# A change to a kernel

A Trainium2 kernel in Tile for eight cores. Each change is traced through the code before it is run; then its result is given, and at the end why.

## The reference

~~~python
import numpy as np
import jax
import jax.numpy as jnp
def _softmax(x, axis=-1):
    return jax.nn.softmax(x, axis=axis)
def _gelu(x):
    return jax.nn.gelu(x, approximate=True)
def _silu(x):
    return jax.nn.silu(x)
def _sigmoid(x):
    return jax.nn.sigmoid(x)
def _layernorm(x, axis=-1, eps=1e-05):
    m = jnp.mean(x, axis=axis, keepdims=True)
    v = jnp.var(x, axis=axis, keepdims=True)
    return (x - m) / jnp.sqrt(v + eps)
def _scatter_add(tgt, idx, src, axis=0):
    return tgt.at[idx].add(src)
def _segment_sum(src, seg, n):
    return jax.ops.segment_sum(src, seg, n)
kernel_name = 'mk_xattn_ffn_d1_seqx_r4_8832a4'
def setup_float32(seed: int=0):
    np.random.seed(seed)
    _w = jnp.asarray
    def _rec_inputs():
        import jax
        import jax.numpy as jnp
        _rk = jax.random.key(0)
        x = -0.0002928 + 1 * jax.random.normal(jax.random.fold_in(_rk, 1), (16, 128, 256), jnp.float32)
        _lenS = 128 - jax.random.randint(jax.random.fold_in(_rk, 7), (16,), 0, max(1, 128 // 4) + 1, jnp.int32)
        _lenS2 = 128 - jax.random.randint(jax.random.fold_in(_rk, 8), (16,), 0, max(1, 128 // 4) + 1, jnp.int32)
        _ctx_1024P = jax.random.normal(jax.random.fold_in(_rk, 11), (16, 16, 256), jnp.float32)
        _ctx_1024c = jax.random.dirichlet(jax.random.fold_in(_rk, 511), 0.3 * jnp.ones((16,), jnp.float32), (16, 128))
        _ctx_1024t = jnp.einsum('bsk,bkd->bsd', _ctx_1024c, _ctx_1024P)
        _ctx_1024t = _ctx_1024t * jax.lax.rsqrt(jnp.mean(jnp.square(_ctx_1024t)) + 1e-12) * 0.953939
        ctx_1024 = -1.39393e-06 + 0.999914 * (_ctx_1024t + 0.3 * jax.random.normal(jax.random.fold_in(_rk, 611), (16, 128, 256), jnp.float32))
        return (x, ctx_1024)
    x, ctx_1024 = _rec_inputs()
    def _L0_xattn_setup():
        import jax, jax.numpy as jnp
        import numpy as np
        D_MODEL = 256
        H = 16
        D_K = D_MODEL // H
        key = jax.random.key(0)
        ks = jax.random.split(key, 11)
        B, S = (2, 512)
        scale = 1.0 / np.sqrt(D_MODEL)
        inp = {'q': jax.random.normal(ks[0], (B, S, D_MODEL), jnp.float32), 'k': jax.random.normal(ks[1], (B, S, D_MODEL), jnp.float32), 'v': jax.random.normal(ks[2], (B, S, D_MODEL), jnp.float32), 'w_q': jax.random.normal(ks[3], (D_MODEL, D_MODEL), jnp.float32) * scale, 'b_q': jnp.zeros((D_MODEL,), jnp.float32), 'w_k': jax.random.normal(ks[4], (D_MODEL, D_MODEL), jnp.float32) * scale, 'b_k': jnp.zeros((D_MODEL,), jnp.float32), 'w_v': jax.random.normal(ks[5], (D_MODEL, D_MODEL), jnp.float32) * scale, 'b_v': jnp.zeros((D_MODEL,), jnp.float32), 'w_o': jax.random.normal(ks[6], (D_MODEL, D_MODEL), jnp.float32) * scale, 'b_o': jnp.zeros((D_MODEL,), jnp.float32)}
        return inp
    _L0_xattn_all = _L0_xattn_setup()
    _L0_xattn_in = {k: v for k, v in _L0_xattn_all.items() if k in ('w_q', 'b_q', 'w_k', 'b_k', 'w_v', 'b_v', 'w_o', 'b_o')}
    del _L0_xattn_all
    def _L0_ffn_setup():
        import jax, jax.numpy as jnp
        import numpy as np
        import math
        BETA = 0.9
        THRESHOLD = 1.0
        NUM_STEPS = 5
        ALPHA = 2.0
        @jax.custom_vjp
        def spike_fn(u):
            return (u > 0).astype(u.dtype)
        def _spike_fwd(u):
            return (spike_fn(u), u)
        def _spike_bwd(u, g):
            s = jnp.pi / 2.0 * ALPHA * u
            return (g * (ALPHA / 2.0) / (1.0 + s * s),)
        spike_fn.defvjp(_spike_fwd, _spike_bwd)
        key = jax.random.key(0)
        k1, k2, k3 = jax.random.split(key, 3)
        n_embd = 256
        x = jax.random.normal(k1, (4, 512, n_embd), dtype=jnp.float32)
        W_fc = jax.random.normal(k2, (4 * n_embd, n_embd), dtype=jnp.float32) / math.sqrt(n_embd)
        W_proj = jax.random.normal(k3, (n_embd, 4 * n_embd), dtype=jnp.float32) / math.sqrt(4 * n_embd)
        return {'x': x, 'W_fc': W_fc, 'W_proj': W_proj}
    _L0_ffn_all = _L0_ffn_setup()
    _L0_ffn_in = {k: v for k, v in _L0_ffn_all.items() if k in ('W_fc', 'W_proj')}
    del _L0_ffn_all
    return {'x': x, 'ctx_1024': ctx_1024, 'L0_xattn_w_q': _L0_xattn_in['w_q'], 'L0_xattn_b_q': _L0_xattn_in['b_q'], 'L0_xattn_w_k': _L0_xattn_in['w_k'], 'L0_xattn_b_k': _L0_xattn_in['b_k'], 'L0_xattn_w_v': _L0_xattn_in['w_v'], 'L0_xattn_b_v': _L0_xattn_in['b_v'], 'L0_xattn_w_o': _L0_xattn_in['w_o'], 'L0_xattn_b_o': _L0_xattn_in['b_o'], 'L0_ffn_W_fc': _L0_ffn_in['W_fc'], 'L0_ffn_W_proj': _L0_ffn_in['W_proj']}
def reference_float32(x, ctx_1024, L0_xattn_w_q, L0_xattn_b_q, L0_xattn_w_k, L0_xattn_b_k, L0_xattn_w_v, L0_xattn_b_v, L0_xattn_w_o, L0_xattn_b_o, L0_ffn_W_fc, L0_ffn_W_proj):
    import jax
    import jax.numpy as jnp
    def _L0_xattn_ref(q, k, v, w_q, b_q, w_k, b_k, w_v, b_v, w_o, b_o):
        import jax, jax.numpy as jnp
        import numpy as np
        D_MODEL = 256
        H = 16
        D_K = D_MODEL // H
        B, S, _ = q.shape
        def proj(x, w, b):
            y = x @ w.T + b
            return y.reshape(B, S, H, D_K).transpose(0, 2, 1, 3)
        Q = proj(q, w_q, b_q)
        K = proj(k, w_k, b_k)
        V = proj(v, w_v, b_v)
        scores = jnp.einsum('bhsd,bhtd->bhst', Q, K) / jnp.sqrt(jnp.float32(D_K))
        attn = jax.nn.softmax(scores, axis=-1)
        out = jnp.einsum('bhst,bhtd->bhsd', attn, V)
        out = out.transpose(0, 2, 1, 3).reshape(B, S, H * D_K)
        return out @ w_o.T + b_o
    def _L0_ffn_ref(x, W_fc, W_proj):
        import jax, jax.numpy as jnp
        import numpy as np
        import math
        BETA = 0.9
        THRESHOLD = 1.0
        NUM_STEPS = 5
        ALPHA = 2.0
        @jax.custom_vjp
        def spike_fn(u):
            return (u > 0).astype(u.dtype)
        def _spike_fwd(u):
            return (spike_fn(u), u)
        def _spike_bwd(u, g):
            s = jnp.pi / 2.0 * ALPHA * u
            return (g * (ALPHA / 2.0) / (1.0 + s * s),)
        spike_fn.defvjp(_spike_fwd, _spike_bwd)
        h = jnp.square(jax.nn.relu(jnp.einsum('bsd,fd->bsf', x, W_fc)))
        y = jnp.einsum('bsf,df->bsd', h, W_proj)
        def step(mem, _):
            reset = jax.lax.stop_gradient(spike_fn(mem - THRESHOLD))
            mem_new = BETA * mem + y - reset * THRESHOLD
            spk = spike_fn(mem_new - THRESHOLD)
            return (mem_new, spk)
        mem0 = jnp.zeros_like(y)
        _, spks = jax.lax.scan(step, mem0, None, length=NUM_STEPS)
        return jnp.sum(spks, axis=0) / NUM_STEPS
    x = x + _L0_xattn_ref(_layernorm(x, axis=-1), ctx_1024, ctx_1024, L0_xattn_w_q, L0_xattn_b_q, L0_xattn_w_k, L0_xattn_b_k, L0_xattn_w_v, L0_xattn_b_v, L0_xattn_w_o, L0_xattn_b_o)
    x = x + _L0_ffn_ref(_layernorm(x, axis=-1), L0_ffn_W_fc, L0_ffn_W_proj)
    return x
_drawn_inputs = setup_float32
def setup_float32(seed=0):
    import zlib
    import numpy as np
    out = dict(_drawn_inputs(seed))
    spreads = {'L0_xattn_b_q': (0.0, 0.289),
     'L0_xattn_b_k': (0.0, 0.8),
     'L0_xattn_b_v': (0.0, 0.1),
     'L0_xattn_b_o': (0.0, 0.1)}
    factors = {}
    for name, (base, spread) in spreads.items():
        noise = np.random.default_rng([zlib.crc32(name.encode()), seed]).standard_normal(out[name].shape)
        drawn = base * np.exp(spread * noise) if base else spread * noise
        out[name] = jnp.asarray(drawn.astype(out[name].dtype))
    for name, factor in factors.items():
        out[name] = (out[name] * factor).astype(out[name].dtype)
    return out
def setup_inputs():
    return {k: jnp.asarray(v).astype(jnp.bfloat16) for k, v in setup_float32(0).items()}
def reference(**inputs):
    out = reference_float32(**{k: v.astype(jnp.float32) for k, v in inputs.items()})
    return jax.tree.map(lambda v: v.astype(jnp.bfloat16), out)
~~~

## The kernel

This version passes the check below.

~~~python
from contextlib import ExitStack
import concourse.tile as tile
from concourse import bass, mybir
from concourse.libnrt import (
    PhysicalAddress,
    get_dma_mask_from_physical,
    logical_to_physical_core_id,
)
CORES = 8
EPS = 1e-5
ALL = ("core_a", "core_b", "hbm")
def input_shard_spec():
    return {
        "x": (ALL, None, None), "ctx_1024": (ALL, None, None),
        "L0_ffn_W_fc": (ALL, None), "L0_ffn_W_proj": (None, ALL),
    }
def lif_thresholds(beta=0.9, steps=5):
    def count(y):
        mem, n = 0.0, 0
        for _ in range(steps):
            mem = beta * mem + y - (1.0 if mem > 1.0 else 0.0)
            n += mem > 1.0
        return n
    out = []
    for k in range(1, steps + 1):
        lo, hi = 0.0, 4.0
        for _ in range(80):
            mid = 0.5 * (lo + hi)
            lo, hi = (lo, mid) if count(mid) >= k else (mid, hi)
        out.append(lo)
    return out
def kernel(tc: tile.TileContext, ins: dict, outs: list) -> None:
    nc = tc.nc
    bf, f32, i32 = mybir.dt.bfloat16, mybir.dt.float32, mybir.dt.int32
    Alu, Act = mybir.AluOpType, mybir.ActivationFunctionType
    P, D, H, F, NB = 128, 256, 16, 1024, 2
    S5 = 5.0
    out = outs[0]
    with (
        tc.sbuf_pool(name="const", bufs=1) as cp,
        tc.sbuf_pool(name="work", bufs=2) as wp,
        tc.psum_pool(name="psum", bufs=1) as ps,
    ):
        ring, taken = list(range(8)), [0]
        def bank(shape, dt=f32, at=None):
            if at is None:
                at = ring.pop(0)
                ring.append(at)
            taken[0] += 1
            return ps.tile(shape, dt, name=f"s{taken[0]}", offset=2048 * at)
        def vcopy(dst, src):
            nc.vector.tensor_copy(dst, src)
        def acopy(dst, src):
            nc.scalar.copy(dst, src)
        def mm(dst, lhsT, rhs, start=True, stop=True, **kw):
            nc.tensor.matmul(dst, lhsT=lhsT, rhs=rhs, start=start, stop=stop, **kw)
        with tc.manual_schedule(), ExitStack() as ctx_stack:
            def load(name, ap, shape):
                t = cp.tile(shape, bf, name=name)
                nc.sync.dma_start(out=t[:], in_=ap)
                return t
            def wload(n):
                return load(n, ins["L0_xattn_" + n][:, :].rearrange("(c p) d -> p c d", p=P), [P, 2, D])
            x = load("x_sb", ins["x"][:, :, :].rearrange("b s d -> s b d"), [P, NB, D])
            ctx = load("ctx_sb", ins["ctx_1024"][:, :, :].rearrange("b s d -> s b d"), [P, NB, D])
            wk, wq = wload("w_k"), wload("w_q")
            wfc = load("wfc", ins["L0_ffn_W_fc"][:, :], [P, 1, D])
            wpr = load("wpr", ins["L0_ffn_W_proj"][:, :].rearrange("(c p) f -> p c f", p=P), [P, 2, P])
            wv, wo = wload("w_v"), wload("w_o")
            WS = (176, 80)
            CS = (slice(0, WS[0]), slice(WS[0], D))
            bqk = cp.tile([P, D], bf, name="bqk")
            bvo = cp.tile([P, D], bf, name="bvo")
            def bload(eng, t, i, n):
                eng.dma_start(out=t[i:i + 1, :], in_=ins["L0_xattn_" + n][:].unsqueeze(0))
            junk = cp.tile([P, D], bf, name="junk")
            nc.vector.memset(junk[:], 0.5)
            for t in (bqk, bvo):
                nc.vector.memset(t[:].bitcast(mybir.dt.uint32), 0)
            nc.vector.memset(bvo[32:33, CS[1]], 0.5)
            ident = cp.tile([P, P], bf, name="ident")
            nc.gpsimd.memset(ident[:], 1.0)
            nc.gpsimd.affine_select(
                out=ident[:], in_=ident[:], pattern=[[1, P]], compare_op=Alu.is_equal,
                fill=0.0, base=0, channel_multiplier=-1,
            )
            pidx = cp.tile([P, 1], i32, name="pidx")
            nc.gpsimd.iota(pidx[:], pattern=[[0, 1]], base=0, channel_multiplier=1)
            bload(nc.gpsimd, bqk, 0, "b_k")
            bload(nc.gpsimd, bqk, 1, "b_q")
            bload(nc.gpsimd, bvo, 0, "b_v")
            bload(nc.gpsimd, bvo, 1, "b_o")
            def warm(n, cols=D):
                wt = bank([P, D])
                for _ in range(n):
                    mm(wt[:, :cols], junk[:, :P], junk[:, :cols])
            warm(11)
            mhalf = cp.tile([P, 1], f32, name="mhalf")
            nc.vector.memset(mhalf[:], -0.5)
            V = cp.tile([P, NB, H, 17], bf, name="V")
            nc.vector.memset(V[:, :, :, 16:17], 1.0)
            pbit = cp.tile([P, 1], i32, name="pbit")
            nc.vector.tensor_scalar(pbit[:], pidx[:], 16, None, Alu.bitwise_and)
            mask = cp.tile([P, 2], f32, name="mask")
            nc.vector.tensor_scalar(mask[:, 1:2], pbit[:], 0.25 / 16, None, Alu.mult)
            nc.vector.tensor_scalar(mask[:, 0:1], mask[:, 1:2], -1.0, 0.25, Alu.mult, Alu.add)
            cen = cp.tile([P, 2, D], bf, name="cen")
            nc.vector.memset(cen[:], -1.0 / D)
            wmine = cp.tile([P, 4, P], bf, name="wmine")
            wall = cp.tile([P, CORES, 4 * P], bf, name="wall")
            every = [cp.tile([P, CORES - 1, D], bf, name=f"every{b}") for b in range(NB)]
            cc = ctx_stack.enter_context(tc.collective(
                replica_groups=[list(range(CORES))], shared_outs=[t[:] for t in (wall, *every)], sems=1 + NB))
            stats = cp.tile([P, NB, 6], f32, name="stats")
            mv = cp.tile([P, NB, 2], f32, name="mv")
            rstd = cp.tile([P, NB], f32, name="rstd")
            xn = cp.tile([P, NB, D], bf, name="xn")
            xc = cp.tile([P, NB, D], bf, name="xc")
            for b in range(NB):
                nc.vector.bn_stats(stats[:, b, :], x[:, b, :])
                nc.vector.bn_aggr(mv[:, b, :], stats[:, b, :])
                nc.vector.tensor_scalar(rstd[:, b:b + 1], mv[:, b, 1:2], EPS, None, Alu.add)
                nc.gpsimd.tensor_tensor(rstd[:, b:b + 1], rstd[:, b:b + 1], mhalf[:], Alu.pow)
            def norm_apply(b):
                nc.vector.tensor_scalar(
                    xn[:, b, :], x[:, b, :], mv[:, b, 0:1], rstd[:, b:b + 1], Alu.subtract, Alu.mult
                )
            def center(b):
                nc.gpsimd.tensor_tensor(
                    xc[:, b, :], x[:, b, :], mv[:, b, 0:1].to_broadcast([P, D]), Alu.subtract)
            def transposed(dst, src, rs, cs, copy, at=None):
                pt = bank([P, len(cs), len(rs), P], bf, at)
                for i, c in enumerate(cs):
                    for j, r in enumerate(rs):
                        nc.tensor.transpose(pt[:, i, j, :], src[:, r, c * P:(c + 1) * P], ident[:])
                to = dst[:, cs[0]:cs[-1] + 1, rs[0] * P:(rs[-1] + 1) * P]
                if copy is None:
                    return lambda eng: eng(to, pt[:].rearrange("p c r q -> p c (r q)"))
                copy(to, pt[:].rearrange("p c r q -> p c (r q)"))
            def sq(name):
                return cp.tile([P, 2, D], bf, name=name)
            ctxT, xnT, wkT, wqT, wvT, woT, woC = (
                sq(n) for n in ("ctxT", "xnT", "wkT", "wqT", "wvT", "woT", "woC"))
            K = cp.tile([P, 2, D], bf, name="K")
            Q = cp.tile([P, 2, 2, D], bf, name="Q")
            kept = {}
            def keep(name, b, shape, dt=bf):
                if (name, b) not in kept:
                    kept[name, b] = cp.tile(shape, dt, name=f"{name}{b}")
                return kept[name, b]
            def bsl(b):
                return slice(b * P, (b + 1) * P)
            def proj(pt, wT, actT, bias, b, c):
                mm(pt, bqk[:, c * P:(c + 1) * P], pick(bias), True, False)
                for k in range(2):
                    mm(pt, wT[:, k, c * P:(c + 1) * P], actT[:, k, bsl(b)], False, k == 1)
            def kproj(b, copy):
                kt = bank([P, 2, P])
                for c in range(2):
                    proj(kt[:, c, :], wkT, ctxT, 0, b, c)
                copy(K[:, :, bsl(b)], kt[:])
            def qproj(b, c, eng):
                qt = bank([P, P])
                proj(qt[:], wqT, xnT, 1, b, c)
                if eng == "v":
                    nc.vector.tensor_tensor(
                        Q[:, c, :, bsl(b)], qt[:].unsqueeze(1).to_broadcast([P, 2, P]),
                        mask[:].unsqueeze(2).to_broadcast([P, 2, P]), Alu.mult)
                else:
                    for i in range(2):
                        nc.scalar.mul(Q[:, c, i, bsl(b)], qt[:], mask[:, i:i + 1])
            def qproj_both(b):
                qt = bank([P, 2, P])
                for c in range(2):
                    proj(qt[:, c, :], wqT, xnT, 1, b, c)
                nc.vector.tensor_tensor(
                    Q[:, :, :, bsl(b)], qt[:].unsqueeze(2).to_broadcast([P, 2, 2, P]),
                    mask[:].unsqueeze(1).unsqueeze(3).to_broadcast([P, 2, 2, P]), Alu.mult)
            E = {}
            def scores(b, j):
                sc = bank([P, 2, 2, P])
                for c in range(2):
                    mm(sc[:, c, :, :], K[32 * j:32 * j + 32, c, bsl(b)], Q[32 * j:32 * j + 32, c, :, bsl(b)],
                       tile_position=(32 * j, 0))
                e = cp.tile([P, 2, 2, P], bf, name=f"e{b}{j}")
                nc.scalar.activation(e[:], sc[:], Act.Exp)
                E[b, j] = e
            def values():
                vt = bank([P, NB, D])
                for b in range(NB):
                    mm(vt[:, b, :], pick(0), bvo[:], True, False)
                    for k in range(2):
                        mm(vt[:, b, :], ctxT[:, k, bsl(b)], wvT[:, k, :], False, k == 1)
                nc.vector.tensor_scalar(
                    V[:, :, :, 0:16], vt[:].rearrange("p b (h e) -> p b h e", e=16), S5, None, Alu.mult)
            def pick(i, n=P, of=ident):
                return of[:, i:i + 1].to_broadcast([P, n])
            theta = cp.tile([P, 5], f32, name="theta")
            theta_eps = cp.tile([P, 5], f32, name="theta_eps")
            for k, th in enumerate(lif_thresholds()):
                nc.gpsimd.memset(theta[:, k:k + 1], th)
                nc.gpsimd.memset(theta_eps[:, k:k + 1], th * EPS * S5 * S5)
            identh = cp.tile([P, P], bf, name="identh")
            nc.gpsimd.tensor_scalar(identh[:], ident[:], 0.5, None, Alu.mult)
            ident5 = cp.tile([P, P], bf, name="ident5")
            nc.gpsimd.tensor_scalar(ident5[:], ident[:], S5, None, Alu.mult)
            sel = cp.tile([P, 1], bf, name="sel")
            heads = cp.tile([P, 2, 8], bf, name="heads")
            K_SCALE, NORM_LIMIT = 1.0 / 64, 8.0
            for i, scale in enumerate((K_SCALE, 1.0)):
                nc.gpsimd.memset(heads[:, i, :], scale)
            for base, step, sign in ((0, 16, -1), (15, 16, 1)):
                nc.gpsimd.affine_select(
                    out=heads[:], in_=heads[:], pattern=[[0, 2], [sign * step, 8]], compare_op=Alu.is_ge,
                    fill=0.0, base=base, channel_multiplier=-sign,
                )
            ones = cp.tile([P, 1], bf, name="ones")
            nc.gpsimd.memset(ones[:], 1.0)
            mean_w = cp.tile([P, 1], bf, name="mean_w")
            nc.gpsimd.memset(mean_w[:], 1.0 / D)
            transposed(ctxT, ctx, (0, 1), (0, 1), acopy)
            transposed(wkT, wk, (0, 1), (0, 1), acopy)
            norm_apply(0)
            transposed(wqT, wq, (0, 1), (0, 1), vcopy)
            transposed(xnT, xn, (0,), (0, 1), vcopy)
            norm_apply(1)
            for c in range(2):
                nc.gpsimd.tensor_scalar(cen[:, c, c * P:(c + 1) * P], ident[:], -1.0 / D, None, Alu.add)
            kproj(0, acopy)
            browc = cp.tile([P, D], bf, name="browc")
            bsum = cp.tile([P, 1], f32, name="bsum")
            bmean = cp.tile([P, 1], f32, name="bmean")
            nc.vector.reduce_sum(bsum[:], bvo[:], axis=mybir.AxisListType.X)
            nc.gpsimd.tensor_scalar(bmean[:], bsum[:], 1.0 / D, None, Alu.mult)
            qproj(0, 0, "v")
            qproj(0, 1, "a")
            transposed(xnT, xn, (1,), (0, 1), vcopy)
            kproj(1, acopy)
            wmt = bank([P, 4, P], bf)
            for k in range(2):
                nc.tensor.transpose(wmt[:, k, :], wfc[:, 0, k * P:(k + 1) * P], ident[:])
                nc.tensor.transpose(wmt[:, 2 + k, :], wpr[:, k, :], ident[:])
            vcopy(wmine[:], wmt[:])
            transposed(wvT, wv, (0, 1), (0, 1), acopy)
            inc = cc.remote_dma_broadcast_einops(
                wall[:], wmine[:].rearrange("p k f -> p (k f)"), remote_sem=cc.sems[0], repeat="R p f -> S p R f")
            cc.wait_inc(cc.sems[0], inc, acquire=[wall[:]])
            center(0)
            center(1)
            nc.gpsimd.tensor_tensor(browc[:], bvo[:], bmean[:].to_broadcast([P, D]), Alu.subtract)
            nc.gpsimd.tensor_tensor(sel[:], ident5[:, 1:2], ident5[:, 32:33], Alu.add)
            bo_pick = sel[:].to_broadcast([P, P])
            sqk = cp.tile([P, 2, D], bf, name="sqk")
            sqq = cp.tile([P, 2, 2, D], bf, name="sqq")
            norms = bank([P, 2, 2, NB, 8])
            def square_q(b):
                nc.vector.tensor_tensor(sqq[:, :, :, bsl(b)], Q[:, :, :, bsl(b)], Q[:, :, :, bsl(b)], Alu.mult)
            def norms_k():
                for c in range(2):
                    for b in range(NB):
                        mm(norms[:, 0, c, b, :], sqk[:, c, bsl(b)], heads[:, 0, :])
            def norms_q(b):
                for c in range(2):
                    for i in range(2):
                        mm(norms[:, 1, c, b, :], sqq[:, c, i, bsl(b)], heads[:, 1, :], i == 0, i == 1)
            square_q(0)
            nc.vector.tensor_tensor(sqk[:], K[:], K[:], Alu.mult)
            for j in range(4):
                scores(0, j)
            qproj_both(1)
            square_q(1)
            values()
            wct = bank([P, 2, D])
            for k in range(2):
                for r in range(2):
                    mm(wct[:, k, :], wo[:, r, k * P:(k + 1) * P], cen[:, r, :], r == 0, r == 1)
            vcopy(woC[:], wct[:])
            scores(1, 0)
            scores(1, 1)
            norms_k()
            norms_q(0)
            norms_q(1)
            within = cp.tile([P, 64], bf, name="within")
            counts = cp.tile([P, 1], bf, name="counts")
            count = cp.tile([1, 1], i32, name="count")
            nc.vector.tensor_scalar(
                within[:], norms[:].rearrange("p a c b h -> p (a c b h)"), NORM_LIMIT, 0.0, Alu.is_le, Alu.add,
                accum_out=counts[:])
            count_ps = bank([1, 1])
            def safe_scores(b):
                for j in range(4):
                    sc = bank([P, 2, 2, P])
                    for c in range(2):
                        for i in range(2):
                            mm(sc[:, c, i, :], Q[32 * j:32 * j + 32, c, i, bsl(b)], K[32 * j:32 * j + 32, c, bsl(b)],
                               tile_position=(32 * j, 0))
                    top = wp.tile([P, 2, 2], f32, name="top")
                    nc.vector.reduce_max(top[:], sc[:], axis=mybir.AxisListType.X)
                    less = wp.tile([P, 2, 2, P], f32, name="less")
                    nc.vector.tensor_tensor(
                        less[:], sc[:], top[:].unsqueeze(3).to_broadcast([P, 2, 2, P]), Alu.subtract)
                    eb = wp.tile([P, 2, 2, P], bf, name="eb")
                    nc.scalar.activation(eb[:], less[:], Act.Exp)
                    et = bank([P, 2, 2, P], bf)
                    for c in range(2):
                        for i in range(2):
                            nc.tensor.transpose(et[:, c, i, :], eb[:, c, i, :], ident[:])
                    vcopy(E[b, j][:], et[:])
            fin = cp.tile([P, NB, D], bf, name="fin")
            atts, attTs, xcps, x2cs, x2s = {}, {}, {}, {}, {}
            rs, h2s, yss, inds = {}, {}, {}, {}
            def attend(b, half):
                    if half == 0:
                        atts[b] = keep("att", b, [P, 2, 2, 4, 16])
                    att = atts[b]
                    at = bank([P, 2, 4, 17])
                    for jj in range(2):
                        j = 2 * half + jj
                        for c in range(2):
                            for i in range(2):
                                mm(at[:, c, 2 * jj + i, :], E[b, j][:, c, i, :], V[:, b, 8 * c + 2 * j + i, :])
                    rec = wp.tile([P, 2, 4], f32, name="rec")
                    nc.vector.reciprocal(rec[:], at[:, :, :, 16])
                    nc.vector.tensor_tensor(
                        att[:, :, half], at[:, :, :, 0:16], rec[:].unsqueeze(3).to_broadcast([P, 2, 4, 16]), Alu.mult)
            def attend_T(b, copy):
                atp = bank([P, 2, P], bf)
                attf = atts[b][:].rearrange("p c n h e -> p (c n h e)")
                for k in range(2):
                    nc.tensor.transpose(atp[:, k, :], attf[:, k * P:(k + 1) * P], ident[:])
                attT = keep("attT", b, [P, 2, P])
                copy(attT[:], atp[:])
                attTs[b] = attT
            def center2_start(b):
                xcps[b] = [bank([P, P]) for _ in range(2)]
                for c in range(2):
                    cs = slice(c * P, (c + 1) * P)
                    mm(xcps[b][c][:], browc[:, cs], pick(1, of=ident5), True, False)
                    mm(xcps[b][c][:], xc[:, b, cs], ident5[:], False, False)
            def center2(b, copies):
                x2c = wp.tile([P, 2, P], bf, name="x2c")
                for c in range(2):
                    for k in range(2):
                        mm(xcps[b][c][:], woC[:, k, c * P:(c + 1) * P], attTs[b][:, k, :], False, k == 1)
                    copies[c](x2c[:, c, :], xcps[b][c][:])
                x2cs[b] = x2c
            def variance(b):
                sqr = wp.tile([P, 2, P], bf, name="sqr")
                nc.gpsimd.tensor_tensor(sqr[:], x2cs[b][:], x2cs[b][:], Alu.mult)
                vb = bank([P, 1])
                for c in range(2):
                    mm(vb[:], sqr[:, c, :], mean_w[:], c == 0, c == 1)
                thr = wp.tile([P, 5], f32, name="thr")
                nthr = wp.tile([P, 5], f32, name="nthr")
                nc.vector.scalar_tensor_tensor(thr[:], theta[:], vb[:], theta_eps[:], Alu.mult, Alu.add)
                nc.vector.tensor_scalar(nthr[:], thr[:], -1.0, None, Alu.mult)
                return thr, nthr
            def residual(b):
                x2s[b] = bank([P, D], at=(5, 2)[b])
                mm(x2s[b][:], bo_pick, bvo[:], True, False)
                mm(x2s[b][:], ident5[:], x[:, b, :], False, False)
                for k in range(2):
                    mm(x2s[b][:], attTs[b][:, k, :], woT[:, k, :], False, False)
            hidden_units = ((0, 3), (3, 6), (6, 8))
            def hidden(b, n, eng):
                lo, hi = hidden_units[n]
                if n == 0:
                    rs[b] = wp.tile([P, 8, P], bf, name="r")
                    h2s[b] = wp.tile([P, 8, P], bf, name="h2")
                hp = bank([P, hi - lo, P])
                for f in range(lo, hi):
                    for k in range(2):
                        mm(hp[:, f - lo, :], wall[:, f, k * P:(k + 1) * P], x2cs[b][:, k, :], k == 0, k == 1)
                if eng == "v":
                    nc.vector.tensor_scalar(rs[b][:, lo:hi, :], hp[:], 0.0, None, Alu.max)
                else:
                    nc.scalar.activation(rs[b][:, lo:hi, :], hp[:], Act.Relu)
            def square(b, n):
                lo, hi = hidden_units[n]
                nc.vector.tensor_tensor(h2s[b][:, lo:hi, :], rs[b][:, lo:hi, :], rs[b][:, lo:hi, :], Alu.mult)
            def drive(b, c):
                y = bank([P, WS[c]])
                for f in range(8):
                    mm(y[:], h2s[b][:, f, :], wall[:, f, 2 * P + CS[c].start:2 * P + CS[c].stop], f == 0, f == 7)
                yss[b, c] = y
            def spikes(b, c, thr, nthr):
                ind = inds[b, c] = wp.tile([P, 5, WS[c]], bf, name=f"ind{c}")
                if c == 0:
                    shape = [P, 5, WS[0]]
                    nc.vector.tensor_tensor(
                        ind[:], yss[b, 0][:].unsqueeze(1).to_broadcast(shape),
                        thr[:].unsqueeze(2).to_broadcast(shape), Alu.is_gt)
                else:
                    for k in range(5):
                        nc.scalar.activation(ind[:, k, :], yss[b, 1][:], Act.Sign, bias=nthr[:, k:k + 1])
            def finish(b, eng):
                for n, m in enumerate((ident, identh)):
                    for k in range(5):
                        mm(x2s[b][:, CS[n]], m[:], inds[b, n][:, k, :], False, n == 1 and k == 4)
                if eng == "v":
                    nc.vector.tensor_scalar(fin[:, b, :], x2s[b][:], 0.2, None, Alu.mult)
                else:
                    nc.scalar.activation(fin[:, b, :], x2s[b][:], Act.Copy, scale=0.2)
            attend(0, 0)
            attend(0, 1)
            scores(1, 2)
            scores(1, 3)
            mm(count_ps[:], counts[:], ones[:])
            vcopy(count[:], count_ps[:])
            for at in (2, 5):
                ring.remove(at)
            evacuate = transposed(woT, wo, (0, 1), (0, 1), None, at=2)
            warm(3)
            attend_T(0, vcopy)
            engines = [mybir.EngineType.PE, mybir.EngineType.Activation, mybir.EngineType.DVE]
            n_within = nc.values_load(count[:], engines=engines)
            with tc.If(n_within != 64 * P, preferred_fallthrough_block=False):
                for b in range(NB):
                    safe_scores(b)
                attend(0, 0)
                attend(0, 1)
                attend_T(0, vcopy)
            center2_start(0)
            center2(0, (acopy, acopy))
            attend(1, 0)
            evacuate(acopy)
            attend(1, 1)
            hidden(0, 0, "a")
            hidden(0, 1, "v")
            attend_T(1, vcopy)
            hidden(0, 2, "a")
            square(0, 0)
            center2_start(1)
            residual(0)
            square(0, 1)
            square(0, 2)
            center2(1, (acopy, acopy))
            t0 = variance(0)
            drive(0, 0)
            spikes(0, 0, *t0)
            hidden(1, 0, "a")
            hidden(1, 1, "a")
            hidden(1, 2, "a")
            drive(0, 1)
            for n in range(3):
                square(1, n)
            t1 = variance(1)
            spikes(0, 1, *t0)
            drive(1, 0)
            drive(1, 1)
            spikes(1, 0, *t1)
            spikes(1, 1, *t1)
            finish(0, "v")
            residual(1)
            finish(1, "a")
            dst = out[:, :, :].rearrange("(r b) s d -> s b r d", b=NB)
            for arm in tc.SwitchCoreId([mybir.EngineType.Pool, mybir.EngineType.SP], n=128):
                rank = arm.logical % CORES
                node = arm.logical - rank
                to = PhysicalAddress.from_phys(logical_to_physical_core_id(node))
                if rank == 0:
                    cc.wait_entry_barrier(synchronizes=[e[:] for e in every])
                    total = 0
                    for r in range(1, CORES):
                        frm = logical_to_physical_core_id(node + r)
                        total += bin(get_dma_mask_from_physical(frm, to.phys)).count("1")
                for b in range(NB):
                    if rank:
                        cc.remote_dma(
                            every[b][:, rank - 1, :], fin[:, b, :], remote_sem=cc.sems[1 + b],
                            pid=to.pnc, routing_id=to.rid,
                            dma_engine_mask=get_dma_mask_from_physical(arm.pa.phys, to.phys),
                        )
                    else:
                        nc.sync.dma_start(out=dst[:, b, 0, :], in_=fin[:, b, :])
                        cc.wait_inc(cc.sems[1 + b], total, acquire=[every[b][:]])
                        nc.sync.dma_start(out=dst[:, b, 1:, :], in_=every[b][:])
~~~

## The check

Each version is built for the chip and then run in the instruction-level simulator with its race detector on. The run must end, and the outputs must be finite and agree with the reference within bounds. A version can fail by a data race, a semaphore race, a deadlock, NaN or inf, wrong values, a read of memory that it has not written, or a refusal by the build. The simulator fills memory that was never written with NaN and refuses most reads of bytes that still belong to an earlier tile. Tile gives a tile its slot at its first write; tiles of one tag take their slots in the order in which the code first writes them, while other ready work may be reordered; a deadlock over slots is found when the kernel is built. The race detector takes semaphore waits and drains, with what follows from them, as order. Queue order serves between TensorE's matmuls and transposes, except in the row-tile case below; on another engine it does not order a compute instruction's write after an earlier compute instruction's read, whatever the distance. It also counts as data races, when nothing orders them, two engines on one PSUM bank and 32-partition quadrant, reads included; two matmuls from different row tiles of one tiling mode into one bank and quadrant; and two Pool instructions in which different Q7 cores both read or both write the same 16 partitions, the cores being counted from each operand's start partition. A wait on an engine's compute instruction covers its earlier compute instructions. Most reads of SBUF or PSUM bytes last written under another tensor's name are refused, padding included.

## Change 1, to the kernel above

~~~diff
--- before.py
+++ after.py
@@ -70,14 +70,14 @@
             WS = (176, 80)
             CS = (slice(0, WS[0]), slice(WS[0], D))
             bqk = cp.tile([P, D], bf, name="bqk")
-            bvo = cp.tile([P, D], bf, name="bvo")
+            bv = cp.tile([P, D], bf, name="bv")
+            bo = cp.tile([P, D], bf, name="bo")
             def bload(eng, t, i, n):
                 eng.dma_start(out=t[i:i + 1, :], in_=ins["L0_xattn_" + n][:].unsqueeze(0))
             junk = cp.tile([P, D], bf, name="junk")
             nc.vector.memset(junk[:], 0.5)
-            for t in (bqk, bvo):
+            for t in (bqk, bv):
                 nc.vector.memset(t[:].bitcast(mybir.dt.uint32), 0)
-            nc.vector.memset(bvo[32:33, CS[1]], 0.5)
             ident = cp.tile([P, P], bf, name="ident")
             nc.gpsimd.memset(ident[:], 1.0)
             nc.gpsimd.affine_select(
@@ -88,8 +88,8 @@
             nc.gpsimd.iota(pidx[:], pattern=[[0, 1]], base=0, channel_multiplier=1)
             bload(nc.gpsimd, bqk, 0, "b_k")
             bload(nc.gpsimd, bqk, 1, "b_q")
-            bload(nc.gpsimd, bvo, 0, "b_v")
-            bload(nc.gpsimd, bvo, 1, "b_o")
+            bload(nc.gpsimd, bv, 0, "b_v")
+            nc.gpsimd.dma_start(out=bo[:], in_=ins["L0_xattn_b_o"][:].unsqueeze(0).to_broadcast([P, D]))
             def warm(n, cols=D):
                 wt = bank([P, D])
                 for _ in range(n):
@@ -106,6 +106,12 @@
             nc.vector.tensor_scalar(mask[:, 0:1], mask[:, 1:2], -1.0, 0.25, Alu.mult, Alu.add)
             cen = cp.tile([P, 2, D], bf, name="cen")
             nc.vector.memset(cen[:], -1.0 / D)
+            for c in range(2):
+                nc.vector.tensor_scalar(cen[:, c, c * P:(c + 1) * P], ident[:], -1.0 / D, None, Alu.add)
+            identh = cp.tile([P, P], bf, name="identh")
+            nc.vector.tensor_scalar(identh[:], ident[:], 0.5, None, Alu.mult)
+            ident5 = cp.tile([P, P], bf, name="ident5")
+            nc.vector.tensor_scalar(ident5[:], ident[:], S5, None, Alu.mult)
             wmine = cp.tile([P, 4, P], bf, name="wmine")
             wall = cp.tile([P, CORES, 4 * P], bf, name="wall")
             every = [cp.tile([P, CORES - 1, D], bf, name=f"every{b}") for b in range(NB)]
@@ -125,9 +131,6 @@
                 nc.vector.tensor_scalar(
                     xn[:, b, :], x[:, b, :], mv[:, b, 0:1], rstd[:, b:b + 1], Alu.subtract, Alu.mult
                 )
-            def center(b):
-                nc.gpsimd.tensor_tensor(
-                    xc[:, b, :], x[:, b, :], mv[:, b, 0:1].to_broadcast([P, D]), Alu.subtract)
             def transposed(dst, src, rs, cs, copy, at=None):
                 pt = bank([P, len(cs), len(rs), P], bf, at)
                 for i, c in enumerate(cs):
@@ -188,26 +191,23 @@
             def values():
                 vt = bank([P, NB, D])
                 for b in range(NB):
-                    mm(vt[:, b, :], pick(0), bvo[:], True, False)
+                    mm(vt[:, b, :], pick(0), bv[:], True, False)
                     for k in range(2):
                         mm(vt[:, b, :], ctxT[:, k, bsl(b)], wvT[:, k, :], False, k == 1)
-                nc.vector.tensor_scalar(
-                    V[:, :, :, 0:16], vt[:].rearrange("p b (h e) -> p b h e", e=16), S5, None, Alu.mult)
-            def pick(i, n=P, of=ident):
-                return of[:, i:i + 1].to_broadcast([P, n])
+                def scaled(b):
+                    nc.vector.tensor_scalar(
+                        V[:, b, :, 0:16], vt[:, b, :].rearrange("p (h e) -> p h e", e=16), S5, None, Alu.mult)
+                return scaled
+            def pick(i):
+                return ident[:, i:i + 1].to_broadcast([P, P])
+            thetas = lif_thresholds()
             theta = cp.tile([P, 5], f32, name="theta")
             theta_eps = cp.tile([P, 5], f32, name="theta_eps")
-            for k, th in enumerate(lif_thresholds()):
+            for k, th in enumerate(thetas):
                 nc.gpsimd.memset(theta[:, k:k + 1], th)
                 nc.gpsimd.memset(theta_eps[:, k:k + 1], th * EPS * S5 * S5)
-            identh = cp.tile([P, P], bf, name="identh")
-            nc.gpsimd.tensor_scalar(identh[:], ident[:], 0.5, None, Alu.mult)
-            ident5 = cp.tile([P, P], bf, name="ident5")
-            nc.gpsimd.tensor_scalar(ident5[:], ident[:], S5, None, Alu.mult)
-            sel = cp.tile([P, 1], bf, name="sel")
             heads = cp.tile([P, 2, 8], bf, name="heads")
-            K_SCALE, NORM_LIMIT = 1.0 / 64, 8.0
-            for i, scale in enumerate((K_SCALE, 1.0)):
+            for i, scale in enumerate((1.0 / 64, 1.0)):
                 nc.gpsimd.memset(heads[:, i, :], scale)
             for base, step, sign in ((0, 16, -1), (15, 16, 1)):
                 nc.gpsimd.affine_select(
@@ -224,14 +224,29 @@
             transposed(wqT, wq, (0, 1), (0, 1), vcopy)
             transposed(xnT, xn, (0,), (0, 1), vcopy)
             norm_apply(1)
-            for c in range(2):
-                nc.gpsimd.tensor_scalar(cen[:, c, c * P:(c + 1) * P], ident[:], -1.0 / D, None, Alu.add)
             kproj(0, acopy)
-            browc = cp.tile([P, D], bf, name="browc")
+            offset = cp.tile([P, D], f32, name="offset")
+            nc.gpsimd.memset(offset[:, CS[0]], 0.0)
+            nc.gpsimd.memset(offset[:, CS[1]], 0.1)
+            bo1 = cp.tile([P, D], f32, name="bo1")
             bsum = cp.tile([P, 1], f32, name="bsum")
-            bmean = cp.tile([P, 1], f32, name="bmean")
-            nc.vector.reduce_sum(bsum[:], bvo[:], axis=mybir.AxisListType.X)
-            nc.gpsimd.tensor_scalar(bmean[:], bsum[:], 1.0 / D, None, Alu.mult)
+            mean = cp.tile([P, NB], f32, name="mean")
+            xb = cp.tile([P, NB, D], f32, name="xb")
+            nc.vector.scalar_tensor_tensor(
+                bo1[:], bo[:], 0.0, offset[:], Alu.add, Alu.add, accum_out=bsum[:])
+            nc.gpsimd.tensor_scalar(bsum[:], bsum[:], -0.1 * WS[1], 1.0 / D, Alu.add, Alu.mult)
+            nc.gpsimd.tensor_tensor(mean[:], mv[:, :, 0], bsum[:].to_broadcast([P, NB]), Alu.add)
+            def add_bias(b):
+                nc.gpsimd.tensor_tensor(xb[:, b, :], x[:, b, :], bo1[:], Alu.add)
+            def center(b):
+                nc.gpsimd.tensor_tensor(xc[:, b, :], xb[:, b, :], off_mean[:, b, :], Alu.subtract)
+            off_mean = cp.tile([P, NB, D], f32, name="off_mean")
+            for b in range(NB):
+                nc.gpsimd.tensor_tensor(
+                    off_mean[:, b, :], offset[:], mean[:, b:b + 1].to_broadcast([P, D]), Alu.add)
+            add_bias(0)
+            center(0)
+            add_bias(1)
             qproj(0, 0, "v")
             qproj(0, 1, "a")
             transposed(xnT, xn, (1,), (0, 1), vcopy)
@@ -245,41 +260,37 @@
             inc = cc.remote_dma_broadcast_einops(
                 wall[:], wmine[:].rearrange("p k f -> p (k f)"), remote_sem=cc.sems[0], repeat="R p f -> S p R f")
             cc.wait_inc(cc.sems[0], inc, acquire=[wall[:]])
-            center(0)
             center(1)
-            nc.gpsimd.tensor_tensor(browc[:], bvo[:], bmean[:].to_broadcast([P, D]), Alu.subtract)
-            nc.gpsimd.tensor_tensor(sel[:], ident5[:, 1:2], ident5[:, 32:33], Alu.add)
-            bo_pick = sel[:].to_broadcast([P, P])
+            NORM_LIMIT = 8.0
             sqk = cp.tile([P, 2, D], bf, name="sqk")
-            sqq = cp.tile([P, 2, 2, D], bf, name="sqq")
-            norms = bank([P, 2, 2, NB, 8])
-            def square_q(b):
-                nc.vector.tensor_tensor(sqq[:, :, :, bsl(b)], Q[:, :, :, bsl(b)], Q[:, :, :, bsl(b)], Alu.mult)
-            def norms_k():
-                for c in range(2):
-                    for b in range(NB):
-                        mm(norms[:, 0, c, b, :], sqk[:, c, bsl(b)], heads[:, 0, :])
-            def norms_q(b):
-                for c in range(2):
-                    for i in range(2):
-                        mm(norms[:, 1, c, b, :], sqq[:, c, i, bsl(b)], heads[:, 1, :], i == 0, i == 1)
-            square_q(0)
+            sqq = cp.tile([P, NB, 2, 2, P], bf, name="sqq")
+            nc.vector.tensor_tensor(sqq[:, 0], Q[:, :, :, bsl(0)], Q[:, :, :, bsl(0)], Alu.mult)
             nc.vector.tensor_tensor(sqk[:], K[:], K[:], Alu.mult)
             for j in range(4):
                 scores(0, j)
-            qproj_both(1)
-            square_q(1)
-            values()
+            qt = bank([P, 2, P])
+            for c in range(2):
+                proj(qt[:, c, :], wqT, xnT, 1, 1, c)
+            nc.vector.tensor_tensor(
+                Q[:, :, :, bsl(1)], qt[:].unsqueeze(2).to_broadcast([P, 2, 2, P]),
+                mask[:].unsqueeze(1).unsqueeze(3).to_broadcast([P, 2, 2, P]), Alu.mult)
+            scale_values = values()
+            scale_values(0)
+            nc.vector.tensor_tensor(sqq[:, 1], Q[:, :, :, bsl(1)], Q[:, :, :, bsl(1)], Alu.mult)
+            scale_values(1)
+            norms = bank([P, 2, 2, NB, 8])
+            for c in range(2):
+                for b in range(NB):
+                    mm(norms[:, 0, c, b, :], sqk[:, c, bsl(b)], heads[:, 0, :])
+                    for i in range(2):
+                        mm(norms[:, 1, c, b, :], sqq[:, b, c, i, :], heads[:, 1, :], i == 0, i == 1)
             wct = bank([P, 2, D])
             for k in range(2):
                 for r in range(2):
                     mm(wct[:, k, :], wo[:, r, k * P:(k + 1) * P], cen[:, r, :], r == 0, r == 1)
-            vcopy(woC[:], wct[:])
+            acopy(woC[:], wct[:])
             scores(1, 0)
             scores(1, 1)
-            norms_k()
-            norms_q(0)
-            norms_q(1)
             within = cp.tile([P, 64], bf, name="within")
             counts = cp.tile([P, 1], bf, name="counts")
             count = cp.tile([1, 1], i32, name="count")
@@ -287,6 +298,8 @@
                 within[:], norms[:].rearrange("p a c b h -> p (a c b h)"), NORM_LIMIT, 0.0, Alu.is_le, Alu.add,
                 accum_out=counts[:])
             count_ps = bank([1, 1])
+            mm(count_ps[:], counts[:], ones[:])
+            vcopy(count[:], count_ps[:])
             def safe_scores(b):
                 for j in range(4):
                     sc = bank([P, 2, 2, P])
@@ -335,8 +348,7 @@
                 xcps[b] = [bank([P, P]) for _ in range(2)]
                 for c in range(2):
                     cs = slice(c * P, (c + 1) * P)
-                    mm(xcps[b][c][:], browc[:, cs], pick(1, of=ident5), True, False)
-                    mm(xcps[b][c][:], xc[:, b, cs], ident5[:], False, False)
+                    mm(xcps[b][c][:], xc[:, b, cs], ident5[:], True, False)
             def center2(b, copies):
                 x2c = wp.tile([P, 2, P], bf, name="x2c")
                 for c in range(2):
@@ -356,11 +368,9 @@
                 nc.vector.tensor_scalar(nthr[:], thr[:], -1.0, None, Alu.mult)
                 return thr, nthr
             def residual(b):
-                x2s[b] = bank([P, D], at=(5, 2)[b])
-                mm(x2s[b][:], bo_pick, bvo[:], True, False)
-                mm(x2s[b][:], ident5[:], x[:, b, :], False, False)
+                x2s[b] = bank([P, D], at=X2[b])
                 for k in range(2):
-                    mm(x2s[b][:], attTs[b][:, k, :], woT[:, k, :], False, False)
+                    mm(x2s[b][:], attTs[b][:, k, :], woT[:, k, :], k == 0, False)
             hidden_units = ((0, 3), (3, 6), (6, 8))
             def hidden(b, n, eng):
                 lo, hi = hidden_units[n]
@@ -378,14 +388,15 @@
             def square(b, n):
                 lo, hi = hidden_units[n]
                 nc.vector.tensor_tensor(h2s[b][:, lo:hi, :], rs[b][:, lo:hi, :], rs[b][:, lo:hi, :], Alu.mult)
-            def drive(b, c):
-                y = bank([P, WS[c]])
+            def drive(b, n):
+                y = bank([P, WS[n]])
                 for f in range(8):
-                    mm(y[:], h2s[b][:, f, :], wall[:, f, 2 * P + CS[c].start:2 * P + CS[c].stop], f == 0, f == 7)
-                yss[b, c] = y
-            def spikes(b, c, thr, nthr):
-                ind = inds[b, c] = wp.tile([P, 5, WS[c]], bf, name=f"ind{c}")
-                if c == 0:
+                    mm(y[:], h2s[b][:, f, :], wall[:, f, 2 * P + CS[n].start:2 * P + CS[n].stop], f == 0, f == 7)
+                yss[b, n] = y
+            def spikes(b, n, t):
+                thr, nthr = t
+                ind = inds[b, n] = wp.tile([P, 5, WS[n]], bf, name=f"ind{n}")
+                if n == 0:
                     shape = [P, 5, WS[0]]
                     nc.vector.tensor_tensor(
                         ind[:], yss[b, 0][:].unsqueeze(1).to_broadcast(shape),
@@ -393,25 +404,20 @@
                 else:
                     for k in range(5):
                         nc.scalar.activation(ind[:, k, :], yss[b, 1][:], Act.Sign, bias=nthr[:, k:k + 1])
-            def finish(b, eng):
-                for n, m in enumerate((ident, identh)):
-                    for k in range(5):
-                        mm(x2s[b][:, CS[n]], m[:], inds[b, n][:, k, :], False, n == 1 and k == 4)
-                if eng == "v":
-                    nc.vector.tensor_scalar(fin[:, b, :], x2s[b][:], 0.2, None, Alu.mult)
-                else:
-                    nc.scalar.activation(fin[:, b, :], x2s[b][:], Act.Copy, scale=0.2)
+            def add_spikes(b, n):
+                for k in range(5):
+                    mm(x2s[b][:, CS[n]], (ident, identh)[n][:], inds[b, n][:, k, :], False, n == 1 and k == 4)
+            def finish(b):
+                nc.vector.scalar_tensor_tensor(fin[:, b, :], x2s[b][:], 0.2, xb[:, b, :], Alu.mult, Alu.add)
+            X2 = (7, 4)
             attend(0, 0)
             attend(0, 1)
             scores(1, 2)
             scores(1, 3)
-            mm(count_ps[:], counts[:], ones[:])
-            vcopy(count[:], count_ps[:])
-            for at in (2, 5):
+            for at in X2:
                 ring.remove(at)
-            evacuate = transposed(woT, wo, (0, 1), (0, 1), None, at=2)
-            warm(3)
-            attend_T(0, vcopy)
+            evacuate = transposed(woT, wo, (0, 1), (0, 1), None, at=X2[1])
+            warm(2)
             engines = [mybir.EngineType.PE, mybir.EngineType.Activation, mybir.EngineType.DVE]
             n_within = nc.values_load(count[:], engines=engines)
             with tc.If(n_within != 64 * P, preferred_fallthrough_block=False):
@@ -419,40 +425,44 @@
                     safe_scores(b)
                 attend(0, 0)
                 attend(0, 1)
-                attend_T(0, vcopy)
+            attend_T(0, vcopy)
             center2_start(0)
-            center2(0, (acopy, acopy))
+            center2(0, (vcopy, vcopy))
+            evacuate(acopy)
             attend(1, 0)
-            evacuate(acopy)
             attend(1, 1)
             hidden(0, 0, "a")
             hidden(0, 1, "v")
-            attend_T(1, vcopy)
             hidden(0, 2, "a")
             square(0, 0)
+            square(0, 1)
+            attend_T(1, vcopy)
             center2_start(1)
             residual(0)
-            square(0, 1)
             square(0, 2)
             center2(1, (acopy, acopy))
             t0 = variance(0)
             drive(0, 0)
-            spikes(0, 0, *t0)
+            spikes(0, 0, t0)
+            drive(0, 1)
             hidden(1, 0, "a")
             hidden(1, 1, "a")
             hidden(1, 2, "a")
-            drive(0, 1)
+            spikes(0, 1, t0)
             for n in range(3):
                 square(1, n)
             t1 = variance(1)
-            spikes(0, 1, *t0)
+            add_spikes(0, 0)
+            add_spikes(0, 1)
+            finish(0)
+            residual(1)
             drive(1, 0)
+            spikes(1, 0, t1)
             drive(1, 1)
-            spikes(1, 0, *t1)
-            spikes(1, 1, *t1)
-            finish(0, "v")
-            residual(1)
-            finish(1, "a")
+            add_spikes(1, 0)
+            spikes(1, 1, t1)
+            add_spikes(1, 1)
+            finish(1)
             dst = out[:, :, :].rearrange("(r b) s d -> s b r d", b=NB)
             for arm in tc.SwitchCoreId([mybir.EngineType.Pool, mybir.EngineType.SP], n=128):
                 rank = arm.logical % CORES
~~~

### Trace

**Step 1. Hunks in order.**
1. `bvo` splits into `bv` (zeroed, row 0 loaded) and `bo` (bias b_o). The memset `bvo[32:33, CS[1]] = 0.5` is gone.
2. `bo` is filled by one broadcast DMA on Pool.
3. The `cen` diagonals, `identh` and `ident5` move from Pool to Vector, earlier.
4. The old `center` is removed.
5. `values` returns a per-`b` scaler, `pick` loses `of`, and `sel` goes.
6. `offset`, `bo1`, `bsum`, `mean`, `xb`, `off_mean` are new f32 tiles.
7. `sqq` is re-laid out, norms matmuls are regrouped, `woC` is copied by ScalarE, and the count comes earlier.
8. `center2_start` loses the `browc` matmul. `residual` loses the bias and x matmuls.
9. `finish` is split. The last add uses `xb`. The kept banks become `X2 = (7, 4)`.
10. `attend_T(0)` leaves the If and the tail is reordered.

**Step 2. New names: who writes before the first read?** `bv` is zeroed over all 128 rows, then row 0 is loaded, so `pick(0)` contracts over defined rows. `bo` is written on all partitions by `bo[:] <- ...to_broadcast([P, D])`; the source repeats, not the destination, which the DMA page of the Trainium skill permits. `offset` is written in `CS[0]` = 0..175 and `CS[1]` = 176..255, together all 256 columns. `off_mean` is named inside `center`, but its tile is created before `center(0)` is called. `mean` reads `mv[:, :, 0]`, and both `b` were aggregated in the statistics loop. `add_bias(1)` stands before `center(1)`. `X2` is set before `residual` is called. Nothing is read unwritten.

**Step 3. Operand legality.** The Pool operations touch only SBUF tiles, all starting at partition 0, so each core keeps its own 16 partitions. `finish` takes `x2s[b]` from PSUM and `xb` from SBUF, one PSUM tensor input. The `bo1` instruction has two SBUF inputs both starting in quadrant 0, and its accumulator output is f32. The `sqq[:, 0]` products have matching shapes [P,2,2,P]. These are legal. Growth is about 6 KiB a partition, small.

**Step 4. PSUM ring, run by hand.** Initial order is 0..7. warm takes 0, ctxT 1, wkT 2, wqT 3, xnT 4, kproj(0) 5, the two qproj 6 and 7, xnT again 0, kproj(1) 1, wmt 2, wvT 3. scores(0,0..3) take 4,5,6,7; `qt` 0; `vt` 1; norms 2; `wct` 3; scores(1,0) 4; scores(1,1) 5; `count_ps` 6; attend(0,0) 7; attend(0,1) 0; scores(1,2) 1; scores(1,3) 2.

The ring is now 3,4,5,6,7,0,1,2; removal of 7 and 4 leaves 3,5,6,0,1,2. The `woT` transpose takes 4, warm(2) takes 3. The If takes 8 + 8 + 2 = 18 banks, a multiple of 6, so the ring is again 5,6,0,1,2,3.

Does a tile get overwritten while still wanted? attend_T(0) is 5, center2_start(0) is 6 and 0, attend(1,·) 1 and 2, hidden(0,·) 3,5,6, attend_T(1) 0, center2_start(1) 1 and 2, residual(0) fixed 7, variance(0) 3, drive(0,0) 5, drive(0,1) 6, hidden(1,·) 0,1,2, variance(1) 3, residual(1) fixed 4, drive(1,·) 5 and 6. Each earlier holder has its last read written above the next first write: `center2(1, ...)` precedes hidden(1,1), `evacuate(acopy)` precedes residual(1), `spikes(0, 1, t0)` precedes drive(1,1). Dependencies point backwards in program order, so no cycle appears.

**Step 5. Accumulation bits.** In `norms`, each query pair is `i == 0, i == 1` with nothing between, so a later start clears only bits of finished groups. In `x2s`, `k == 0` starts over all 256 columns, and `add_spikes` then accumulates into written columns. In `xcps`, `xc` starts and the `woC` matmuls add; the two `c` have separate banks. The row-tiled matmuls of `scores` use different banks per `j`, and reuse of 4 and 5 follows the ScalarE `Exp` read of the old tile. Sound.

**Step 6. Slots and the If.** `x2c`, `r`, `h2`, `sqr`, `thr`, `nthr`, `ind0`, `ind1` are made twice with two slots. `attend_T(0, vcopy)` after the If reads `atts[0]` whichever branch wrote it. Wait counts in the collective are untouched, since `fin` is still one source per `b`.

**Step 7. The centred path: does the offset cancel?** `bsum` = sum(bo) + 0.1·80, then minus 0.1·80, times 1/256, gives mean(bo). `mean` = mean(x) + mean(bo). `off_mean` = offset + mean, and `xc` = x + bo + offset − offset − mean. This equals the former `xc` plus `browc`. The 0.1 cancels here whatever its value, so the spike thresholds are unaffected.

**Step 8. The output path: is the offset the right constant?** Columns 176..255 use `Act.Sign`, with five values of ±1 passed through `identh`, 0.5. With c spikes of 5 their sum is 0.5·(2c − 5) = c − 2.5. `finish` computes `x2s·0.2 + xb`, so this term yields 0.2c − 0.5. The reference wants 0.2c, so `xb` must bring +0.5.

In the old code `sel` held 5 at row 32 against 0.5 in `bvo`, which is 2.5 before the 0.2 and 0.5 after it. In the new code the only compensating line is `nc.gpsimd.memset(offset[:, CS[1]], 0.1)`, reaching the output through `bo1` and `add_bias`. That gives 0.2c − 0.4.

Is the missing 0.4 supplied elsewhere? The residual is 5·att·woT, times 0.2 it is the plain attention output; its bias matmul is removed. `V` carries only `S5` and b_v. `ident` serves `n == 0` only. Nothing supplies it.

**Step 9. Size.** Columns 0..175 are right: `is_gt` gives 0/1, times 0.2, with offset 0. Columns 176..255, 80 of 256, are too low by exactly 0.4 in every row. Outputs are of order one, since x has unit spread. The rms error over all elements is about 0.4·sqrt(80/256) = 0.22, far above bf16 rounding. The check's bounds are not printed, but a constant shift over 31% of the columns is hard to fit in any useful bound.

**Step 10. Weighing.** Banks, slots, writers and operand rules close from the printed lines. The one fault is certain on every schedule and finite: the sign-form spike offset is 0.1 where 0.5 is needed after the scale of 0.2. The expected first failure is wrong values.

Verdict before the run: it gives wrong values (chance of passing: 4 in 100).

### Result

The version gave wrong values.

~~~text
AssertionError: relative error 1.729318e-01 > 2e-2
assert 0.17293181140061997 < 0.02
~~~

## Trying a fix

Step 8 found this fault: `offset[:, CS[1]]` supplies 0.1 where the sign sum needs 0.5, and step 9's 0.4 over 80 of 256 columns is the likely source of relative error 1.729318e-01 against 2e-2. The `bsum` correction has to change with the memset.

~~~diff
--- before.py
+++ after.py
@@ -228,5 +228,5 @@
             offset = cp.tile([P, D], f32, name="offset")
             nc.gpsimd.memset(offset[:, CS[0]], 0.0)
-            nc.gpsimd.memset(offset[:, CS[1]], 0.1)
+            nc.gpsimd.memset(offset[:, CS[1]], 0.5)
             bo1 = cp.tile([P, D], f32, name="bo1")
             bsum = cp.tile([P, 1], f32, name="bsum")
@@ -235,5 +235,5 @@
             nc.vector.scalar_tensor_tensor(
                 bo1[:], bo[:], 0.0, offset[:], Alu.add, Alu.add, accum_out=bsum[:])
-            nc.gpsimd.tensor_scalar(bsum[:], bsum[:], -0.1 * WS[1], 1.0 / D, Alu.add, Alu.mult)
+            nc.gpsimd.tensor_scalar(bsum[:], bsum[:], -0.5 * WS[1], 1.0 / D, Alu.add, Alu.mult)
             nc.gpsimd.tensor_tensor(mean[:], mv[:, :, 0], bsum[:].to_broadcast([P, NB]), Alu.add)
             def add_bias(b):
~~~

With 0.5 in `offset`, columns 176 to 255 come out as 0.2c - 0.5 + 0.5. Subtracting 0.5 * 80 from `bsum` keeps it the mean of b_o, so `off_mean` still cancels the offset in `xc` and the spike thresholds stay put. Only two constants change, so order, banks and space are untouched. The remaining risk is a smaller numerical fault that the large shift hid. Chance of passing: 95 in 100.

The patched version passed the check.

The run confirms both edits together: with 0.5 in `offset` and 0.5 · `WS[1]` taken off `bsum`, the values agree and no race or deadlock is reported; no chip ran it. It does not test either edit alone. The patch cures the fault, adds no order, and gives up no part of the change. The smaller numerical fault that the forecast feared did not show. No further place holds the wrong constant.

## Why change 1 failed

The deciding rule is arithmetic in the code: a constant that compensates a scaled sum has to be scaled too once it is added after the scale. Here -2.5 in `x2s` becomes -0.5 through the 0.2 in `finish`. Before the change, row 32 of `bvo` and of `sel` put 2.5 in ahead of that scale. A chip would compute the same wrong result.

The trace in hindsight. Step 8 decided it, with step 7 showing that the offset cancels on the centred path, so only the output is hurt. One detail of step 1 is wrong: `bsum` is not a new tile, since the kernel before the change already had it as an f32 tile of [P, 1]; nothing rests on this. The bank sequence of step 4 recounts to the same ring, with 18 banks in the If, and step 9's 0.22 recounts to 0.2236. The failing run reached the comparison of values, so it was neither refused by the build nor deadlocked. The patched version changes two constants and keeps the banks, slots and order, and its pass bears steps 4 to 6 out under the check. No second fault showed.

To carry over. When a compensating constant moves from before a scale to after it, recompute the constant at its new place: here 2.5 before the 0.2 is 0.5 after it, and 0.1 is neither.
